# A change to a kernel

A Trainium2 kernel in raw Bass. Each change is traced through the code before it is run; then its result is given, and at the end why.

## The inputs

The reference program's inputs, by name, type and shape:

~~~text
x: float32 [4, 128, 64, 64]
L0_conv_g_w: float32 [64, 128]
L0_conv_g_b: float32 [64]
L0_conv_theta_w: float32 [64, 128]
L0_conv_theta_b: float32 [64]
L0_conv_phi_w: float32 [64, 128]
L0_conv_phi_b: float32 [64]
L0_conv_W_w: float32 [128, 64]
L0_conv_W_b: float32 [128]
L1_conv_Wq: float32 [128, 128]
L1_conv_bq: float32 [128]
L1_conv_Wk: float32 [128, 128]
L1_conv_bk: float32 [128]
L1_conv_Wv: float32 [128, 128]
L1_conv_bv: float32 [128]
~~~

## The kernel

This version passes the check below. Parts that the changes do not touch are left out, as marked.

~~~python
from contextlib import ExitStack
import concourse.bass as bass
from concourse import mybir
ALU = mybir.AluOpType
ACT = mybir.ActivationFunctionType
AX = mybir.AxisListType
F32 = mybir.dt.float32
F32R = mybir.dt.float32r
P = 128
QB = 512
KT = 128
TPG = 2
GC = TPG * QB
SUB = QB // P
HI_BUFS, LO_BUFS = 4, 2
LAG = 2
PIECES_AT = [2 if s in (9, 11) else 1 if s < 14 else 0 for s in range(16)]
TURN_PIECES_AT = [1] * 12 + [2, 2, 0, 0]
TAKE_AT = 2
DEN_AT = 4
RDEN_AT = 6
OUT_AT = 8
FINISH_AT = (9, 7)
PHI_AT, G_AT = 1, 8
K_AT, V_AT = 10, 12
NEXT_Q_AT = 14
DIAG_AT = 14
ROW_AT = 15
POOL_ADDS = (2, 4, 6, 8, 10, 12)
POOL_SPLITS = (3, 5, 8, 10, 13)
class Step:
    def __init__(self, layer, b, i, i_known, prev, nxt, more, blocks, pieces_per_block, turn_pieces):
        self.layer, self.b, self.i, self.prev, self.nxt = layer, b, i, prev, nxt
        self.parity = i_known % 2
        self.g = b * (2 * blocks) + layer * blocks + i
        self.nth = b * blocks + i
        per_image = 2 * blocks * pieces_per_block + turn_pieces
        self.turn = nxt == 1 and layer == 0
        at_turn = b * per_image + blocks * pieces_per_block
        if self.turn:
            self.pieces = at_turn
        elif nxt == layer:
            self.pieces = b * per_image + layer * (blocks * pieces_per_block + turn_pieces) + (i + 1) * pieces_per_block
        else:
            self.pieces = (b + 1) * per_image
        self.next_q = None
        if i_known < blocks - 2:
            self.next_q = (layer, b, i + 2)
        elif more and layer == 1:
            self.next_q = (0, b + 1, i_known + 2 - blocks)
        elif i_known == blocks - 2 and layer == 0:
            self.next_q = (1, b, 0)
        self.kv = layer == 0 and i_known > 0
        self.phi_g = layer == 1 and more
def build(nc, x, wT_theta, b_theta, wT_phi, b_phi, wT_g, b_g, wT_out, b_out,
          wT_q, b_q, w_k, b_k, wT_v, b_v, ident, out):
    B, C, N = x.shape
    IC = wT_theta.shape[1]
    assert C == P and 2 * IC == P and N % (2 * QB) == 0
    BLOCKS = N // QB
    TILES = N // KT
    GROUPS = TILES // TPG
    PIECES = SUB * (N // GC)
    TURN_PIECES = SUB
    PER_IMAGE = 2 * BLOCKS * PIECES + TURN_PIECES
    assert GROUPS == len(PIECES_AT) and sum(PIECES_AT) == PIECES == sum(TURN_PIECES_AT)
    assert BLOCKS == 8 and LAG == 2 and POOL_ADDS[0] > 0 and POOL_ADDS[-1] < GROUPS - 2
    VSTEP = 2 * IC + 2
    TPC = QB // KT
    SCALES = (1.0, float(C) ** -0.5)
    DVE_ADDS = [s for s in range(GROUPS) if s not in POOL_ADDS]
    DVE_SPLITS = [s for s in range(GROUPS) if s not in POOL_SPLITS]
    CONSTS = 19
    KEY_PAIRS = N // GC
    pieces = [(t, kk * GC, GC, kk) for kk in range(KEY_PAIRS) for t in range(SUB)]
    turn_pieces = pieces[:-SUB] + [(t, N - GC, QB, KEY_PAIRS - 1) for t in range(SUB)]
    last_pieces = [(t, N - QB, QB, KEY_PAIRS) for t in range(SUB)]
    with ExitStack() as ctx:
        def sb(name, shape, dt=F32):
            return ctx.enter_context(nc.sbuf_tensor(name, shape, dt))
        def sem(name):
            return ctx.enter_context(nc.semaphore(name))
        mid = nc.dram_tensor("mid", [B, C, N], F32, kind="Internal").ap()
        scores = ctx.enter_context(nc.psum_tensor("scores", [P, 2, GC], F32))
        rough = ctx.enter_context(nc.psum_tensor("rough", [P, GC], F32))
        acc_out = ctx.enter_context(nc.psum_tensor("acc_out", [P, 2, QB], F32))
# ... lines 87 to 92 left out
        mid_new = sb("mid_new", [P, 2, QB])
        x_kv = sb("x_kv", [P, QB])
        x_q = sb("x_q", [P, QB])
        x_res = sb("x_res", [P, QB])
        q_stage = sb("q_stage", [P, QB], F32R)
        q_whole = sb("q_whole", [P, QB])
        qry_a = sb("qry_a", [P, 2, QB], F32R)
        qry_b = sb("qry_b", [P, 2, QB], F32R)
        whole = sb("whole", [P, 2, QB])
        probs = sb("probs", [P, 2, GC])
        probs_hi = sb("probs_hi", [P, HI_BUFS, GC], F32R)
        probs_lo = sb("probs_lo", [P, LO_BUFS, GC], F32R)
        diag = sb("diag", [P, 2, QB], F32R)
        piece_max = sb("piece_max", [P, SUB, KEY_PAIRS + 1])
        query_max = sb("query_max", [P, SUB])
        sums = sb("sums", [P, 2, GC])
        sums_pool = sb("sums_pool", [P, GC])
# ... lines 110 to 116 left out
        wt_phi = sb("wt_phi", [P, P])
        wt_g = sb("wt_g", [P, IC])
# ... lines 119 to 121 left out
        wt_v = sb("wt_v", [P, C])
# ... lines 123 to 128 left out
        TH_B, PHI_B, OUT_B, Q_B, K_B, V_B, K_S = (vec[:, i:i + 1] for i in range(7))
        g_bias = sb("g_bias", [P, 2])
        def first_image(c):
            place = probs if c < BLOCKS // 2 else sums
            return place[:].rearrange("p a (h c) -> p (a h) c", c=QB)[:, c % (BLOCKS // 2)]
# ... lines 134 to 139 left out
        s_xkv = sem("s_xkv")
        s_xq = sem("s_xq")
        s_xres = sem("s_xres")
        p_q, h_q, l_q = sem("p_q"), sem("h_q"), sem("l_q")
        p_phi, h_phi, l_phi = sem("p_phi"), sem("h_phi"), sem("l_phi")
        p_g, h_g, l_g = sem("p_g"), sem("h_g"), sem("l_g")
        h_k, l_k = sem("h_k"), sem("l_k")
        p_v, h_v, l_v = sem("p_v"), sem("h_v"), sem("l_v")
        s_q_hi = sem("s_q_hi")
        s_settled = {nc.gpsimd: sem("s_settled_pool"), nc.sync: sem("s_settled_sp")}
        s_rough = sem("s_rough")
        s_reduced = sem("s_reduced")
        s_qmax = sem("s_qmax")
# ... lines 153 to 170 left out
        s_done = sem("s_done")
        s_mid = sem("s_mid")
        s_stored = sem("s_stored")
        def cols(t, i, n=QB):
            return t[:, bass.ds(i * n, n)] if not isinstance(i, int) else t[:, i * n:(i + 1) * n]
        def image(t, b):
            return t[b] if isinstance(b, int) else t[bass.ds(b, 1)].rearrange("a c n -> (a c) n")
        def settle(eng):
            eng.sem_inc(s_settled[eng], 1)
        def rd(ap):
            return ap.bitcast(F32)
        def g_part(c, lo):
            at = cols(g_vals, c, TPC * VSTEP).rearrange("p (t c) -> p t c", c=VSTEP)
            return at[:, :, IC + 1:2 * IC + 1] if lo else at[:, :, 0:IC]
# ... lines 185 to 190 left out
        def run_layer(eng, b, layer, prev, more, block):
            def step(i, i_known):
                nxt = layer if i_known < BLOCKS - 1 else (1 if layer == 0 else 0 if more else None)
                st = Step(layer, b, i, i_known, layer if i_known else prev, nxt, more,
                          BLOCKS, PIECES, TURN_PIECES)
                block(st)
            step(0, 0)
            with eng.Fori(0, 2) as j:
# ... lines 199 to 202 left out
        def run_all(eng, turn, block):
            run_layer(eng, 0, 0, None, True, block)
            with eng.Fori(0, B - 1) as b:
                turn(b)
                run_layer(eng, b, 1, None, True, block)
                run_layer(eng, b + 1, 0, 1, True, block)
            turn(B - 1)
            run_layer(eng, B - 1, 1, None, False, block)
# ... lines 211 to 220 left out
        def before(st):
            nth = st.nth - 1
            return st.prev, st.g - 1, nth, 1 - st.parity
        def end_of_layer0(b):
            return 0, b * (2 * BLOCKS) + BLOCKS - 1, b * BLOCKS + BLOCKS - 1, 1
        block = ctx.enter_context(nc.Block())
        @block.sync
        def _(sp):
            for h, place in enumerate((probs, sums)):
# ... lines 230 to 252 left out
            def store_mid(b, i, parity):
                settle(sp)
                sp.dma_start(cols(image(mid, b), i), mid_new[:, parity]).then_inc(s_mid, 16)
            def store_out(b, i):
                settle(sp)
                sp.dma_start(cols(image(out, b), i), result[:]).then_inc(s_stored, 16)
            def block_program(st):
                if st.phi_g:
                    sp.wait_ge(p_phi, (st.b + 1) * BLOCKS + st.i)
                    sp.wait_ge(p_g, (st.b + 1) * BLOCKS + st.i)
                    settle(sp)
                    sp.dma_start(x_kv[:], cols(image(x, st.b + 1), st.i)).then_inc(s_xkv, 16)
                if st.next_q:
                    load_q(st.g + 2, *st.next_q)
                if st.prev is not None:
                    sp.wait_ge(s_done, st.g + 2)
                    if st.prev != st.layer:
                        store_out(st.b - 1, BLOCKS - 1)
                    elif st.prev == 1:
                        store_out(st.b, st.i - 1)
                    else:
                        store_mid(st.b, st.i - 1, 1 - st.parity)
                load_residual(st.g, st.layer, st.b, st.i)
            def turn(b):
                _, g, _, parity = end_of_layer0(b)
                load_q(g + 2, 1, b, 1)
                sp.wait_ge(s_done, g + 3)
                store_mid(b, BLOCKS - 1, parity)
# ... lines 281 to 289 left out
        def _(pe):
            mm = nc.tensor.matmul
            def project(place, w, src, done):
                mm(place, w[:], src, start=True, stop=True).then_inc(done, 1)
            def project_keys(place, w, src, done):
                width = w.shape[1]
                for k in range(TPC):
                    last = mm(place[:, k * width:(k + 1) * width], src[:, k * KT:(k + 1) * KT], w[:],
                              start=True, stop=True)
                last.then_inc(done, 1)
            def next_queries(g, layer, place):
                pe.wait_ge(s_xq, 16 * g + 16)
                project(place, (wt_theta, wt_q)[layer], x_q[:], p_q)
            def rough_piece(layer, piece, place):
                t, k0, width, _ = piece
                keys = (phi_a, k_hi)[layer]
                for c in range(0, width, QB):
                    last = mm(place[:, c:c + QB], q_stage[:, t * P:(t + 1) * P],
                              keys[:, k0 + c:k0 + c + QB], start=True, stop=True)
                last.then_inc(s_rough, 1)
            def shift_row(g, parity):
                pe.wait_ge(s_diag, g + 1)
                pe.wait_ge(s_done, g + 1)
                mm(acc_out[:, parity], ones_r[:], diag[:, parity], start=True, stop=True).then_inc(s_row, 1)
            def score_group(layer, g, parity, s):
                pe.wait_ge(s_probs, (g * GROUPS + s) * 2 + 2)
                qa, qb = qry_a[:, parity], qry_b[:, parity]
                for h in range(TPG):
                    k = slice((s * TPG + h) * KT, (s * TPG + h + 1) * KT)
                    place = scores[:, s % 2, h * QB:(h + 1) * QB]
                    if layer == 0:
                        mm(place, phi_a[:, k], qa, start=True, stop=False)
                        last = mm(place, phi_b[:, k], qb, start=False, stop=True)
                    else:
                        mm(place, k_hi[:, k], qa, start=True, stop=False)
                        mm(place, k_lo[:, k], qa, start=False, stop=False)
                        mm(place, k_hi[:, k], qb, start=False, stop=False)
                        last = mm(place, ones_r[:], diag[:, parity], start=False, stop=True)
                last.then_inc(s_scores, 1)
            def value_group(layer, b, g, nth, parity, s):
                if s == 0:
                    pe.wait_ge(s_done, g + 1)
                wait_split(pe, layer, b, nth, s)
                for h in range(TPG):
                    tile = s * TPG + h
                    hi = probs_hi[:, s % HI_BUFS, h * QB:(h + 1) * QB]
                    lo = probs_lo[:, s % LO_BUFS, h * QB:(h + 1) * QB]
                    o = acc_out[:, parity]
                    mm(o, values(layer, tile, False), hi, start=tile == 0, stop=False)
                    mm(o, values(layer, tile, True), hi, start=False, stop=False)
                    last = mm(o, values(layer, tile, False), lo, start=False, stop=tile == TILES - 1)
                last.then_inc(s_used, 1)
# ... lines 342 to 363 left out
            for c in range(BLOCKS):
# ... lines 365 to 369 left out
                if c == 1:
                    pe.wait_ge(h_q, 1)
                if c % TPG == TPG - 1:
                    for t in range(SUB):
                        m = c // TPG * SUB + t
                        pe.wait_ge(s_reduced, max(m, 1))
                        if t == 0:
                            pe.wait_ge(l_phi, c + 2)
                        place = acc_out[:].rearrange("p h c -> p (h c)") if m % 2 else rough[:]
                        rough_piece(0, pieces[m], place)
            shift_row(0, 0)
            pe.wait_ge(s_reduced, PIECES + 1)
            next_queries(1, 0, rough[:, 0:QB])
            pe.wait_ge(s_ones, 4)
            pe.wait_ge(h_g, BLOCKS)
            pe.wait_ge(l_g, BLOCKS + 1)
            def block_program(st):
                run = turn_pieces if st.turn else pieces
                at = TURN_PIECES_AT if st.turn else PIECES_AT
                m = 0
                def piece():
                    nonlocal m
                    if m == 0:
                        pe.wait_ge(h_q, st.g + 2)
                    if st.turn and run[m][0] == 0:
                        pe.wait_ge(h_k, st.b * BLOCKS + (run[m][1] + run[m][2]) // QB)
                    if st.phi_g and st.nxt == 0 and run[m][0] == 0:
                        pe.wait_ge(l_phi, (st.b + 1) * BLOCKS + (run[m][1] + run[m][2]) // QB + 1)
                    if st.phi_g and s == PHI_AT + 1:
                        pe.wait_ge(h_phi, (st.b + 1) * BLOCKS + st.i + 1)
                    if st.phi_g and s == G_AT + 1:
                        pe.wait_ge(h_g, (st.b + 1) * BLOCKS + st.i + 1)
                    if st.kv and s == V_AT + 1:
                        pe.wait_ge(h_v, st.nth)
                    pe.wait_ge(s_reduced, st.pieces + m + 1)
                    rough_piece(st.nxt, run[m], rough[:])
                    m += 1
                for s in range(GROUPS):
                    if s == ROW_AT and st.nxt == 0:
                        shift_row(st.g + 1, 1 - st.parity)
                    if s == 0:
                        pe.wait_ge(l_q, st.g + 1)
                        if st.layer == 0 and st.prev == 1:
                            pe.wait_ge(l_g, (st.b + 1) * BLOCKS + 1)
                        if st.layer == 0:
                            pe.wait_ge(s_row_sb, st.nth + 1)
                        else:
                            pe.wait_ge(s_diag, st.g + 1)
                    score_group(st.layer, st.g, st.parity, s)
                    if st.nxt is not None and at[s]:
                        piece()
                    if st.prev is not None:
                        layer, g, nth, parity = before(st)
                        if s == DEN_AT:
# ... lines 424 to 430 left out
                    elif st.prev is not None:
                        b = st.b if st.prev == st.layer else st.b - 1
                        value_group(st.prev, b, st.g - 1, st.nth - 1, 1 - st.parity, GROUPS + s - LAG)
                    if st.nxt is not None and at[s] == 2:
                        piece()
                    if s in (PHI_AT, G_AT) and st.phi_g:
                        n = (st.b + 1) * BLOCKS + st.i
                        pe.wait_ge(s_reduced, st.pieces + m + 1)
                        if s == PHI_AT:
                            pe.wait_ge(s_xkv, 16 * (n - BLOCKS) + 16)
                            project(rough[:, 0:QB], wt_phi, x_kv[:], p_phi)
                        else:
                            project_keys(rough[:, QB:GC], wt_g, x_kv[:], p_g)
                    if s == V_AT and st.kv:
                        pe.wait_ge(s_reduced, st.pieces + m + 1)
                        pe.wait_ge(s_done, st.g + 2)
                        project_keys(rough[:, QB:GC], wt_v, mid_new[:, 1 - st.parity], p_v)
                    if s == NEXT_Q_AT and st.next_q:
                        pe.wait_ge(s_reduced, st.pieces + PIECES + 1)
                        next_queries(st.g + 2, st.next_q[0], rough[:, 0:QB])
                if st.nxt is None or st.turn:
                    for s in range(GROUPS - LAG, GROUPS):
                        value_group(st.layer, st.b, st.g, st.nth, st.parity, s)
# ... lines 454 to 457 left out
            def turn(b):
                _, g, nth, parity = end_of_layer0(b)
                pe.wait_ge(s_done, g + 3)
                pe.wait_ge(h_k, nth + 1)
                pe.wait_ge(s_reduced, b * PER_IMAGE + (BLOCKS + 1) * PIECES + 1)
                banks = (rough[:, 0:QB], rough[:, QB:GC], acc_out[:, 0], acc_out[:, 1])
                for t, piece in enumerate(last_pieces):
                    rough_piece(1, piece, banks[t])
                pe.wait_ge(s_probs, (g + 1) * (2 * GROUPS) + 4)
                next_queries(g + 2, 1, scores[:, 0, 0:QB])
                project_keys(scores[:, 1, 0:QB], wt_v, mid_new[:, parity], p_v)
                pe.wait_ge(h_q, g + 3)
                pe.wait_ge(h_v, nth + 1)
                pe.wait_ge(l_k, nth + 2)
                pe.wait_ge(l_v, nth + 2)
            run_all(pe, turn, block_program)
        @block.scalar
        def _(act):
            def copy(dst, src, bias=None, scale=1.0):
                if bias is None:
                    return nc.scalar.activation(dst, src, ACT.Copy)
                return nc.scalar.activation(dst, src, ACT.Identity, bias=bias, scale=scale)
            def take_q(g, layer, src, first=False):
                act.wait_ge(p_q, g + 1)
                if not first:
                    act.wait_ge(l_q, g)
                bias = (TH_B, Q_B)[layer]
                copy(q_whole[:], src, bias)
                copy(q_stage[:], src, bias).then_inc(h_q, 1)
            def take_phi(n, c, src):
                act.wait_ge(p_phi, n + 1)
                act.wait_ge(l_phi, n + 1)
                copy(whole[0:IC, 0], src[0:IC], PHI_B[0:IC])
                copy(cols(phi_b, c)[IC:P], src[IC:P], PHI_B[IC:P])
                copy(cols(phi_a, c), src, PHI_B).then_inc(h_phi, 1)
            def take_g(n, c, src):
                act.wait_ge(p_g, n + 1)
                act.wait_ge(l_g, n + 1)
                src = src[:, 0:TPC * IC]
                copy(whole[:, 1, 0:TPC * IC], src)
                copy(g_part(c, False), src.rearrange("p (t c) -> p t c", c=IC)).then_inc(h_g, 1)
            def make_k(n, c, src):
                act.wait_ge(l_k, n + 1)
                copy(cols(k_hi, c), src, K_B, K_S)
                copy(whole[:, 0], src, K_B, K_S).then_inc(h_k, 1)
            def take_v(n, c, src):
                act.wait_ge(p_v, n + 1)
                act.wait_ge(l_v, n + 1)
                copy(whole[:, 1], src)
                copy(cols(v_vals, c), src).then_inc(h_v, 1)
            def shift_to_row(g, nth, parity):
                act.wait_ge(s_row, nth + 1)
                act.wait_ge(l_q, g + 1)
                copy(qry_b[0:IC, parity], acc_out[0:IC, parity]).then_inc(s_row_sb, 1)
            def take_output(layer, g, parity):
                act.wait_ge(s_used, (g + 1) * GROUPS + HI_BUFS)
                act.wait_ge(s_done, g + 2)
                if layer == 0:
                    copy(y_sb[0:IC + 1], acc_out[0:IC + 1, parity]).then_inc(s_y, 1)
                else:
                    copy(o_sb[:], acc_out[:, parity]).then_inc(s_y, 1)
            def exponentials(layer, prev, b, g, nth, s):
                n = g * GROUPS + s
                act.wait_ge(s_scores, n + 1)
                if s < 2:
                    act.wait_ge(s_split, splits_before(layer, b, nth) + s - 1)
                else:
                    wait_split(act, layer, b, nth, s - 2)
                last, blocks = (s - 2) % GROUPS, nth + (1 if s >= 2 else 0)
                if layer == 1 and last in POOL_ADDS:
                    act.wait_ge(s_plus, blocks * len(POOL_ADDS) + POOL_ADDS.index(last) + 1)
                elif layer == 1 or (s < 2 and prev == 1):
                    act.wait_ge(s_added, blocks * len(DVE_ADDS) + DVE_ADDS.index(last) + 1)
                nc.scalar.activation(probs[:, s % 2], scores[:, s % 2], ACT.Exp,
                                     scale=SCALES[layer]).then_inc(s_probs, 1)
                act.wait_ge(s_used, n + 1)
                nc.scalar.activation(probs_hi[:, s % HI_BUFS], scores[:, s % 2], ACT.Exp,
                                     scale=SCALES[layer]).then_inc(s_probs, 1)
            act.wait_ge(s_const, 16 * CONSTS)
            act.wait_ge(s_vec, 2)
            take_q(0, 0, rough[:, 0:QB], first=True)
            for c in range(BLOCKS):
                take_phi(c, c, scores[:, c % 2, 0:QB])
                take_g(c, c, scores[:, c % 2, QB:GC])
            shift_to_row(0, 0, 0)
            take_q(1, 0, rough[:, 0:QB])
            def block_program(st):
                for s in range(GROUPS):
                    if s == ROW_AT and st.nxt == 0:
                        shift_to_row(st.g + 1, st.nth + 1, 1 - st.parity)
                    if s == TAKE_AT and st.prev is not None:
                        layer, g, _, parity = before(st)
                        take_output(layer, g, parity)
                    exponentials(st.layer, st.prev, st.b, st.g, st.nth, s)
                    if st.phi_g:
                        n = (st.b + 1) * BLOCKS + st.i
                        if s == PHI_AT:
                            act.wait_ge(l_k, (st.b + 1) * BLOCKS + 1)
                            take_phi(n, st.i, rough[:, 0:QB])
                        if s == G_AT:
                            act.wait_ge(l_v, (st.b + 1) * BLOCKS + 1)
                            take_g(n, st.i, rough[:, QB:GC])
                    if st.kv:
                        n, c = st.nth - 1, st.i - 1
                        if s == K_AT:
                            act.wait_ge(s_done, st.g + 2)
                            act.wait_ge(l_phi, (st.b + 1) * BLOCKS + 1)
                            act.wait_ge(l_g, (st.b + 1) * BLOCKS + 1)
                            make_k(n, c, mid_new[:, 1 - st.parity])
                        if s == V_AT:
                            take_v(n, c, rough[:, QB:GC])
                    if s == NEXT_Q_AT and st.next_q:
                        take_q(st.g + 2, st.next_q[0], rough[:, 0:QB])
                if st.nxt is None or st.turn:
                    take_output(st.layer, st.g, st.parity)
            def turn(b):
                _, g, nth, parity = end_of_layer0(b)
                act.wait_ge(s_done, g + 3)
                make_k(nth, BLOCKS - 1, mid_new[:, parity])
                take_q(g + 2, 1, scores[:, 0, 0:QB])
                take_v(nth, BLOCKS - 1, scores[:, 1, 0:QB])
            run_all(act, turn, block_program)
        @block.vector
        def _(dve):
            def reduce_piece(n, piece, src):
                t, _, width, place = piece
                dve.wait_ge(s_rough, n + 1)
                nc.vector.reduce_max(piece_max[:, t, place:place + 1], src[:, 0:width], AX.X).then_inc(s_reduced, 1)
            def shift(g, parity, count, places):
                dve.wait_ge(s_reduced, count + 1)
                nc.vector.reduce_max(query_max[:], piece_max[:, :, 0:places], AX.X).then_inc(s_qmax, 1)
                dve.wait_ge(s_qmax, g + 1)
                nc.vector.tensor_tensor(
                    diag[:, parity].rearrange("p (t c) -> p t c", c=P),
                    neg_ident[:].unsqueeze(1).to_broadcast([P, SUB, P]),
                    query_max[:].unsqueeze(2).to_broadcast([P, SUB, P]), ALU.mult).then_inc(s_diag, 1)
            def split(layer, g, s):
                if layer == 0 and s in POOL_SPLITS:
                    return
                n = g * GROUPS + s
                dve.wait_ge(s_probs, 2 * n + 6)
                dve.wait_ge(s_used, n + 3)
                nc.vector.tensor_tensor(probs_lo[:, s % LO_BUFS], probs[:, s % 2], rd(probs_hi[:, s % HI_BUFS]),
                                        ALU.subtract).then_inc(s_split, 1)
            def add(nth, parity, s):
                if s not in DVE_ADDS:
                    return
                k = DVE_ADDS.index(s)
                if k == 0:
                    nc.vector.tensor_copy(sums[:, parity], probs[:, s % 2]).then_inc(s_added, 1)
                    return
                dve.wait_ge(s_added, (nth + 1) * len(DVE_ADDS) + k)
                nc.vector.tensor_tensor(sums[:, parity], sums[:, parity], probs[:, s % 2],
                                        ALU.add).then_inc(s_added, 1)
# ... lines 612 to 627 left out
            def finish(layer, g, nth, parity):
                dve.wait_ge(s_xres, 16 * g + 16)
                if layer == 0:
                    dve.wait_ge(s_wy, nth + 1)
                    dve.wait_ge(s_mid, 16 * nth + 16)
                    src, dst, bias = acc_out[:, parity], mid_new[:, parity], OUT_B
                else:
                    dve.wait_ge(s_norm, g + 1)
                    src, dst, bias = result[:], result[:], V_B
                nc.vector.scalar_tensor_tensor(out=dst, in0=src, scalar=bias, in1=x_res[:],
                                               op0=ALU.add, op1=ALU.add).then_inc(s_done, 1)
# ... lines 639 to 653 left out
            dve.wait_ge(s_small, 1)
            nc.vector.tensor_copy(K_S, rough[:, 0:1]).then_inc(s_vec, 1)
            nc.vector.tensor_tensor(OUT_B, rough[:, QB:QB + 1], vec[:, 7:8], ALU.add).then_inc(s_vec, 1)
            dve.wait_ge(s_vec, 2)
            for m, piece in enumerate(pieces):
                reduce_piece(m, piece, acc_out[:].rearrange("p h c -> p (h c)") if m % 2 else rough[:])
            shift(0, 0, PIECES, KEY_PAIRS)
            def block_program(st):
                run = turn_pieces if st.turn else pieces
                at = TURN_PIECES_AT if st.turn else PIECES_AT
                m = 0
                for s in range(GROUPS):
                    if st.prev is not None:
                        layer, g, nth, parity = before(st)
                        if s == DEN_AT + 1:
                            reciprocals(g, parity)
                        if s == RDEN_AT + 1:
                            normalise(layer, g, nth, parity)
                        if s == FINISH_AT[layer]:
                            finish(layer, g, nth, parity)
                    if s == DIAG_AT and st.nxt is not None and not st.turn:
                        shift(st.g + 1, 1 - st.parity, st.pieces + PIECES, KEY_PAIRS)
                    if st.nxt is not None and at[s]:
                        reduce_piece(st.pieces + m, run[m], rough[:])
                        m += 1
                    if s > 0:
                        split(st.layer, st.g, s - 1)
                        if st.layer == 1:
                            add(st.nth, st.parity, s - 1)
                    elif st.prev is not None:
                        layer, g, nth, parity = before(st)
                        split(layer, g, GROUPS - 1)
                        if layer == 1:
                            add(nth, parity, GROUPS - 1)
                    if st.nxt is not None and at[s] == 2:
                        reduce_piece(st.pieces + m, run[m], rough[:])
                        m += 1
                if st.nxt is None or st.turn:
                    split(st.layer, st.g, GROUPS - 1)
                    if st.layer == 1:
                        add(st.nth, st.parity, GROUPS - 1)
                    reciprocals(st.g, st.parity)
                    normalise(st.layer, st.g, st.nth, st.parity)
                    finish(st.layer, st.g, st.nth, st.parity)
            def turn(b):
                _, g, _, parity = end_of_layer0(b)
                banks = (rough[:, 0:QB], rough[:, QB:GC], acc_out[:, 0], acc_out[:, 1])
                done = b * PER_IMAGE + (BLOCKS + 1) * PIECES
                for t, piece in enumerate(last_pieces):
                    reduce_piece(done + t, piece, banks[t])
                shift(g + 1, 1 - parity, done + TURN_PIECES, KEY_PAIRS + 1)
            run_all(dve, turn, block_program)
        @block.gpsimd
        def _(pool):
            def lo_part(dst, w, hi, done):
                nc.gpsimd.tensor_tensor(dst, w, rd(hi), ALU.subtract).then_inc(done, 1)
            def split_q(g, parity, first=False):
                pool.wait_ge(h_q, g + 1)
                if not first:
                    pool.wait_ge(s_probs, (g - 1) * (2 * GROUPS) + 4)
                    settle(pool)
                nc.gpsimd.tensor_copy(qry_a[:, parity], rd(q_stage[:])).then_inc(s_q_hi, 1)
                lo_part(qry_b[:, parity], q_whole[:], q_stage[:], l_q)
            def split_phi(n, c):
                pool.wait_ge(h_phi, n + 1)
                at = cols(phi_a, c)[0:IC]
                lo_part(at, whole[0:IC, 0], at, l_phi)
# ... lines 721 to 730 left out
            def split(g, s):
                n = g * GROUPS + s
                pool.wait_ge(s_probs, 2 * n + 6)
                pool.wait_ge(s_used, n + 3)
                nc.gpsimd.tensor_tensor(probs_lo[:, s % LO_BUFS], probs[:, s % 2], rd(probs_hi[:, s % HI_BUFS]),
                                        ALU.subtract).then_inc(s_split_pool, 1)
# ... lines 737 to 746 left out
            def add(g, nth, s):
                k = POOL_ADDS.index(s)
                pool.wait_ge(s_probs, (g * GROUPS + s) * 2 + 5)
                if k == 0:
                    settle(pool)
                    nc.gpsimd.tensor_copy(sums_pool[:], probs[:, s % 2]).then_inc(s_plus, 1)
                    return
                pool.wait_ge(s_plus, (nth + 1) * len(POOL_ADDS) + k)
                nc.gpsimd.tensor_tensor(sums_pool[:], sums_pool[:], probs[:, s % 2],
                                        ALU.add).then_inc(s_plus, 1)
# ... lines 757 to 765 left out
            def block_program(st):
                if st.nxt is not None:
                    split_q(st.g + 1, 1 - st.parity)
                if st.prev == 1:
                    _, g, nth, parity = before(st)
                    fold(g, nth, parity)
                for s in range(GROUPS):
                    if s in POOL_ADDS and st.layer == 1:
                        add(st.g, st.nth, s)
                    if s in POOL_SPLITS and st.layer == 0:
                        split(st.g, s)
                    if st.kv:
                        if s == K_AT:
                            split_k(st.nth - 1, st.i - 1)
                        if s == V_AT + 1:
                            split_v(st.nth - 1, st.i - 1)
                    if s == PHI_AT + 1 and st.phi_g:
                        split_phi((st.b + 1) * BLOCKS + st.i, st.i)
                    if s == G_AT and st.phi_g:
                        split_g((st.b + 1) * BLOCKS + st.i, st.i)
                if st.nxt is None:
                    fold(st.g, st.nth, st.parity)
            def turn(b):
                _, _, nth, _ = end_of_layer0(b)
                split_k(nth, BLOCKS - 1)
                split_v(nth, BLOCKS - 1)
            run_all(pool, turn, block_program)
def kernel(x, L0_conv_g_w, L0_conv_g_b, L0_conv_theta_w, L0_conv_theta_b, L0_conv_phi_w, L0_conv_phi_b,
# ... lines 794 to 797 left out
    def turned(w):
        return np.ascontiguousarray(np.asarray(w).T)
    def column(v):
        return np.asarray(v).reshape(-1, 1)
# ... lines 802 to 814 left out
    args = {n: nc.dram_tensor(n, a.shape, mybir.dt.from_np(a.dtype), kind="ExternalInput").ap()
            for n, a in arrays.items()}
    out = nc.dram_tensor("out", arrays["x"].shape, F32, kind="ExternalOutput").ap()
# ... lines 818 to 821 left out
~~~

## The check

Each version is built for the chip and then run in the instruction-level simulator with its race detector on. The run must end, and the outputs must be finite and agree with the reference within bounds. A version can fail by a data race, a semaphore race, a deadlock, NaN or inf, wrong values, a read of memory that it has not written, or a refusal by the build. The simulator fills memory that was never written with NaN and refuses most reads of bytes that still belong to an earlier tile.

## Change 1, to the kernel above

~~~diff
--- before.py
+++ after.py
@@ -14,35 +14,28 @@
 SUB = QB // P
 HI_BUFS, LO_BUFS = 4, 2
 LAG = 2
-PIECES_AT = [2 if s in (9, 11) else 1 if s < 14 else 0 for s in range(16)]
-TURN_PIECES_AT = [1] * 12 + [2, 2, 0, 0]
+PIECES_AT = [3 if s in (6, 8, 10, 12) else 2 if s < 14 else 0 for s in range(16)]
+TURN_PIECES_AT = [2] * 14 + [0, 0]
 TAKE_AT = 2
 DEN_AT = 4
 RDEN_AT = 6
 OUT_AT = 8
 FINISH_AT = (9, 7)
-PHI_AT, G_AT = 1, 8
-K_AT, V_AT = 10, 12
-NEXT_Q_AT = 14
+PHI_AT, G_AT = 8, 10
+K_AT, V_AT = 10, 10
+NEXT_Q_AT = 12
 DIAG_AT = 14
 ROW_AT = 15
-POOL_ADDS = (2, 4, 6, 8, 10, 12)
-POOL_SPLITS = (3, 5, 8, 10, 13)
+POOL_ADDS = (2, 4, 5, 7, 8, 9, 11, 13)
+POOL_SPLITS = (5, 7, 9, 11)
 class Step:
-    def __init__(self, layer, b, i, i_known, prev, nxt, more, blocks, pieces_per_block, turn_pieces):
+    def __init__(self, layer, b, i, i_known, prev, nxt, more, blocks, pieces_per_block):
         self.layer, self.b, self.i, self.prev, self.nxt = layer, b, i, prev, nxt
         self.parity = i_known % 2
         self.g = b * (2 * blocks) + layer * blocks + i
         self.nth = b * blocks + i
-        per_image = 2 * blocks * pieces_per_block + turn_pieces
         self.turn = nxt == 1 and layer == 0
-        at_turn = b * per_image + blocks * pieces_per_block
-        if self.turn:
-            self.pieces = at_turn
-        elif nxt == layer:
-            self.pieces = b * per_image + layer * (blocks * pieces_per_block + turn_pieces) + (i + 1) * pieces_per_block
-        else:
-            self.pieces = (b + 1) * per_image
+        self.pieces = (self.g + 1) * pieces_per_block
         self.next_q = None
         if i_known < blocks - 2:
             self.next_q = (layer, b, i + 2)
@@ -60,10 +53,8 @@
     BLOCKS = N // QB
     TILES = N // KT
     GROUPS = TILES // TPG
-    PIECES = SUB * (N // GC)
-    TURN_PIECES = SUB
-    PER_IMAGE = 2 * BLOCKS * PIECES + TURN_PIECES
-    assert GROUPS == len(PIECES_AT) and sum(PIECES_AT) == PIECES == sum(TURN_PIECES_AT)
+    PIECES = SUB * BLOCKS
+    assert GROUPS == len(PIECES_AT) and sum(PIECES_AT) == PIECES == sum(TURN_PIECES_AT) + SUB
     assert BLOCKS == 8 and LAG == 2 and POOL_ADDS[0] > 0 and POOL_ADDS[-1] < GROUPS - 2
     VSTEP = 2 * IC + 2
     TPC = QB // KT
@@ -71,10 +62,8 @@
     DVE_ADDS = [s for s in range(GROUPS) if s not in POOL_ADDS]
     DVE_SPLITS = [s for s in range(GROUPS) if s not in POOL_SPLITS]
     CONSTS = 19
-    KEY_PAIRS = N // GC
-    pieces = [(t, kk * GC, GC, kk) for kk in range(KEY_PAIRS) for t in range(SUB)]
-    turn_pieces = pieces[:-SUB] + [(t, N - GC, QB, KEY_PAIRS - 1) for t in range(SUB)]
-    last_pieces = [(t, N - QB, QB, KEY_PAIRS) for t in range(SUB)]
+    pieces = [(t, c) for c in range(BLOCKS) for t in range(SUB)]
+    last_pieces = pieces[-SUB:]
     with ExitStack() as ctx:
         def sb(name, shape, dt=F32):
             return ctx.enter_context(nc.sbuf_tensor(name, shape, dt))
@@ -103,7 +92,7 @@
         probs_hi = sb("probs_hi", [P, HI_BUFS, GC], F32R)
         probs_lo = sb("probs_lo", [P, LO_BUFS, GC], F32R)
         diag = sb("diag", [P, 2, QB], F32R)
-        piece_max = sb("piece_max", [P, SUB, KEY_PAIRS + 1])
+        piece_max = sb("piece_max", [P, SUB, BLOCKS])
         query_max = sb("query_max", [P, SUB])
         sums = sb("sums", [P, 2, GC])
         sums_pool = sb("sums_pool", [P, GC])
@@ -192,7 +181,7 @@
             def step(i, i_known):
                 nxt = layer if i_known < BLOCKS - 1 else (1 if layer == 0 else 0 if more else None)
                 st = Step(layer, b, i, i_known, layer if i_known else prev, nxt, more,
-                          BLOCKS, PIECES, TURN_PIECES)
+                          BLOCKS, PIECES)
                 block(st)
             step(0, 0)
             with eng.Fori(0, 2) as j:
@@ -223,6 +212,9 @@
             return st.prev, st.g - 1, nth, 1 - st.parity
         def end_of_layer0(b):
             return 0, b * (2 * BLOCKS) + BLOCKS - 1, b * BLOCKS + BLOCKS - 1, 1
+        def two_banks(m):
+            return cols(rough, m % 2)
+        four_banks = (rough[:, 0:QB], rough[:, QB:GC], acc_out[:, 0], acc_out[:, 1])
         block = ctx.enter_context(nc.Block())
         @block.sync
         def _(sp):
@@ -301,12 +293,9 @@
                 pe.wait_ge(s_xq, 16 * g + 16)
                 project(place, (wt_theta, wt_q)[layer], x_q[:], p_q)
             def rough_piece(layer, piece, place):
-                t, k0, width, _ = piece
+                t, c = piece
                 keys = (phi_a, k_hi)[layer]
-                for c in range(0, width, QB):
-                    last = mm(place[:, c:c + QB], q_stage[:, t * P:(t + 1) * P],
-                              keys[:, k0 + c:k0 + c + QB], start=True, stop=True)
-                last.then_inc(s_rough, 1)
+                mm(place, q_stage[:, t * P:(t + 1) * P], cols(keys, c), start=True, stop=True).then_inc(s_rough, 1)
             def shift_row(g, parity):
                 pe.wait_ge(s_diag, g + 1)
                 pe.wait_ge(s_done, g + 1)
@@ -370,13 +359,11 @@
                 if c == 1:
                     pe.wait_ge(h_q, 1)
                 if c % TPG == TPG - 1:
-                    for t in range(SUB):
-                        m = c // TPG * SUB + t
-                        pe.wait_ge(s_reduced, max(m, 1))
-                        if t == 0:
-                            pe.wait_ge(l_phi, c + 2)
-                        place = acc_out[:].rearrange("p h c -> p (h c)") if m % 2 else rough[:]
-                        rough_piece(0, pieces[m], place)
+                    pe.wait_ge(l_phi, c + 2)
+                    for m in range((c - 1) * SUB, (c + 1) * SUB):
+                        if m >= SUB:
+                            pe.wait_ge(s_reduced, m - SUB + 2)
+                        rough_piece(0, pieces[m], four_banks[m % SUB])
             shift_row(0, 0)
             pe.wait_ge(s_reduced, PIECES + 1)
             next_queries(1, 0, rough[:, 0:QB])
@@ -384,28 +371,27 @@
             pe.wait_ge(h_g, BLOCKS)
             pe.wait_ge(l_g, BLOCKS + 1)
             def block_program(st):
-                run = turn_pieces if st.turn else pieces
                 at = TURN_PIECES_AT if st.turn else PIECES_AT
+                free_bank = acc_out[:, 1 - st.parity]
                 m = 0
                 def piece():
                     nonlocal m
+                    t, c = pieces[m]
                     if m == 0:
                         pe.wait_ge(h_q, st.g + 2)
-                    if st.turn and run[m][0] == 0:
-                        pe.wait_ge(h_k, st.b * BLOCKS + (run[m][1] + run[m][2]) // QB)
-                    if st.phi_g and st.nxt == 0 and run[m][0] == 0:
-                        pe.wait_ge(l_phi, (st.b + 1) * BLOCKS + (run[m][1] + run[m][2]) // QB + 1)
-                    if st.phi_g and s == PHI_AT + 1:
-                        pe.wait_ge(h_phi, (st.b + 1) * BLOCKS + st.i + 1)
-                    if st.phi_g and s == G_AT + 1:
-                        pe.wait_ge(h_g, (st.b + 1) * BLOCKS + st.i + 1)
-                    if st.kv and s == V_AT + 1:
-                        pe.wait_ge(h_v, st.nth)
-                    pe.wait_ge(s_reduced, st.pieces + m + 1)
-                    rough_piece(st.nxt, run[m], rough[:])
+                    if t == 0 and st.turn:
+                        pe.wait_ge(h_k, st.b * BLOCKS + c + 1)
+                    if t == 0 and st.layer == 1 and st.nxt == 0:
+                        pe.wait_ge(l_phi, (st.b + 1) * BLOCKS + c + 2)
+                    pe.wait_ge(s_reduced, st.pieces + m)
+                    rough_piece(st.nxt, pieces[m], two_banks(m))
                     m += 1
                 for s in range(GROUPS):
                     if s == ROW_AT and st.nxt == 0:
+                        if st.next_q:
+                            pe.wait_ge(h_q, st.g + 3)
+                        elif st.kv:
+                            pe.wait_ge(h_v, st.nth)
                         shift_row(st.g + 1, 1 - st.parity)
                     if s == 0:
                         pe.wait_ge(l_q, st.g + 1)
@@ -416,8 +402,9 @@
                         else:
                             pe.wait_ge(s_diag, st.g + 1)
                     score_group(st.layer, st.g, st.parity, s)
-                    if st.nxt is not None and at[s]:
-                        piece()
+                    if st.nxt is not None:
+                        for _ in range(min(at[s], 2)):
+                            piece()
                     if st.prev is not None:
                         layer, g, nth, parity = before(st)
                         if s == DEN_AT:
@@ -431,23 +418,26 @@
                     elif st.prev is not None:
                         b = st.b if st.prev == st.layer else st.b - 1
                         value_group(st.prev, b, st.g - 1, st.nth - 1, 1 - st.parity, GROUPS + s - LAG)
-                    if st.nxt is not None and at[s] == 2:
+                    if st.nxt is not None and at[s] == 3:
                         piece()
-                    if s in (PHI_AT, G_AT) and st.phi_g:
+                    if s == PHI_AT and st.phi_g:
                         n = (st.b + 1) * BLOCKS + st.i
-                        pe.wait_ge(s_reduced, st.pieces + m + 1)
-                        if s == PHI_AT:
-                            pe.wait_ge(s_xkv, 16 * (n - BLOCKS) + 16)
-                            project(rough[:, 0:QB], wt_phi, x_kv[:], p_phi)
-                        else:
-                            project_keys(rough[:, QB:GC], wt_g, x_kv[:], p_g)
+                        pe.wait_ge(s_xkv, 16 * (n - BLOCKS) + 16)
+                        pe.wait_ge(s_done, st.g + 2)
+                        project(free_bank, wt_phi, x_kv[:], p_phi)
+                    if s == G_AT and st.phi_g:
+                        pe.wait_ge(h_phi, (st.b + 1) * BLOCKS + st.i + 1)
+                        project_keys(free_bank, wt_g, x_kv[:], p_g)
                     if s == V_AT and st.kv:
-                        pe.wait_ge(s_reduced, st.pieces + m + 1)
                         pe.wait_ge(s_done, st.g + 2)
-                        project_keys(rough[:, QB:GC], wt_v, mid_new[:, 1 - st.parity], p_v)
+                        project_keys(free_bank, wt_v, mid_new[:, 1 - st.parity], p_v)
                     if s == NEXT_Q_AT and st.next_q:
-                        pe.wait_ge(s_reduced, st.pieces + PIECES + 1)
-                        next_queries(st.g + 2, st.next_q[0], rough[:, 0:QB])
+                        pe.wait_ge(s_done, st.g + 2)
+                        if st.kv:
+                            pe.wait_ge(h_v, st.nth)
+                        if st.phi_g:
+                            pe.wait_ge(h_g, (st.b + 1) * BLOCKS + st.i + 1)
+                        next_queries(st.g + 2, st.next_q[0], free_bank)
                 if st.nxt is None or st.turn:
                     for s in range(GROUPS - LAG, GROUPS):
                         value_group(st.layer, st.b, st.g, st.nth, st.parity, s)
@@ -459,10 +449,9 @@
                 _, g, nth, parity = end_of_layer0(b)
                 pe.wait_ge(s_done, g + 3)
                 pe.wait_ge(h_k, nth + 1)
-                pe.wait_ge(s_reduced, b * PER_IMAGE + (BLOCKS + 1) * PIECES + 1)
-                banks = (rough[:, 0:QB], rough[:, QB:GC], acc_out[:, 0], acc_out[:, 1])
+                pe.wait_ge(s_reduced, (g + 2) * PIECES - SUB + 1)
                 for t, piece in enumerate(last_pieces):
-                    rough_piece(1, piece, banks[t])
+                    rough_piece(1, piece, four_banks[t])
                 pe.wait_ge(s_probs, (g + 1) * (2 * GROUPS) + 4)
                 next_queries(g + 2, 1, scores[:, 0, 0:QB])
                 project_keys(scores[:, 1, 0:QB], wt_v, mid_new[:, parity], p_v)
@@ -542,6 +531,7 @@
             shift_to_row(0, 0, 0)
             take_q(1, 0, rough[:, 0:QB])
             def block_program(st):
+                free_bank = acc_out[:, 1 - st.parity]
                 for s in range(GROUPS):
                     if s == ROW_AT and st.nxt == 0:
                         shift_to_row(st.g + 1, st.nth + 1, 1 - st.parity)
@@ -551,12 +541,12 @@
                     exponentials(st.layer, st.prev, st.b, st.g, st.nth, s)
                     if st.phi_g:
                         n = (st.b + 1) * BLOCKS + st.i
-                        if s == PHI_AT:
+                        if s == PHI_AT + 1:
                             act.wait_ge(l_k, (st.b + 1) * BLOCKS + 1)
-                            take_phi(n, st.i, rough[:, 0:QB])
-                        if s == G_AT:
+                            take_phi(n, st.i, free_bank)
+                        if s == G_AT + 1:
                             act.wait_ge(l_v, (st.b + 1) * BLOCKS + 1)
-                            take_g(n, st.i, rough[:, QB:GC])
+                            take_g(n, st.i, free_bank)
                     if st.kv:
                         n, c = st.nth - 1, st.i - 1
                         if s == K_AT:
@@ -564,10 +554,10 @@
                             act.wait_ge(l_phi, (st.b + 1) * BLOCKS + 1)
                             act.wait_ge(l_g, (st.b + 1) * BLOCKS + 1)
                             make_k(n, c, mid_new[:, 1 - st.parity])
-                        if s == V_AT:
-                            take_v(n, c, rough[:, QB:GC])
-                    if s == NEXT_Q_AT and st.next_q:
-                        take_q(st.g + 2, st.next_q[0], rough[:, 0:QB])
+                        if s == V_AT + 1:
+                            take_v(n, c, free_bank)
+                    if s == NEXT_Q_AT + 1 and st.next_q:
+                        take_q(st.g + 2, st.next_q[0], free_bank)
                 if st.nxt is None or st.turn:
                     take_output(st.layer, st.g, st.parity)
             def turn(b):
@@ -580,12 +570,12 @@
         @block.vector
         def _(dve):
             def reduce_piece(n, piece, src):
-                t, _, width, place = piece
+                t, c = piece
                 dve.wait_ge(s_rough, n + 1)
-                nc.vector.reduce_max(piece_max[:, t, place:place + 1], src[:, 0:width], AX.X).then_inc(s_reduced, 1)
-            def shift(g, parity, count, places):
-                dve.wait_ge(s_reduced, count + 1)
-                nc.vector.reduce_max(query_max[:], piece_max[:, :, 0:places], AX.X).then_inc(s_qmax, 1)
+                nc.vector.reduce_max(piece_max[:, t, c:c + 1], src, AX.X).then_inc(s_reduced, 1)
+            def shift(g, parity):
+                dve.wait_ge(s_reduced, (g + 1) * PIECES + 1)
+                nc.vector.reduce_max(query_max[:], piece_max[:], AX.X).then_inc(s_qmax, 1)
                 dve.wait_ge(s_qmax, g + 1)
                 nc.vector.tensor_tensor(
                     diag[:, parity].rearrange("p (t c) -> p t c", c=P),
@@ -656,10 +646,9 @@
             nc.vector.tensor_tensor(OUT_B, rough[:, QB:QB + 1], vec[:, 7:8], ALU.add).then_inc(s_vec, 1)
             dve.wait_ge(s_vec, 2)
             for m, piece in enumerate(pieces):
-                reduce_piece(m, piece, acc_out[:].rearrange("p h c -> p (h c)") if m % 2 else rough[:])
-            shift(0, 0, PIECES, KEY_PAIRS)
+                reduce_piece(m, piece, four_banks[m % SUB])
+            shift(0, 0)
             def block_program(st):
-                run = turn_pieces if st.turn else pieces
                 at = TURN_PIECES_AT if st.turn else PIECES_AT
                 m = 0
                 for s in range(GROUPS):
@@ -672,10 +661,11 @@
                         if s == FINISH_AT[layer]:
                             finish(layer, g, nth, parity)
                     if s == DIAG_AT and st.nxt is not None and not st.turn:
-                        shift(st.g + 1, 1 - st.parity, st.pieces + PIECES, KEY_PAIRS)
-                    if st.nxt is not None and at[s]:
-                        reduce_piece(st.pieces + m, run[m], rough[:])
-                        m += 1
+                        shift(st.g + 1, 1 - st.parity)
+                    if st.nxt is not None:
+                        for _ in range(min(at[s], 2)):
+                            reduce_piece(st.pieces + m, pieces[m], two_banks(m))
+                            m += 1
                     if s > 0:
                         split(st.layer, st.g, s - 1)
                         if st.layer == 1:
@@ -685,8 +675,8 @@
                         split(layer, g, GROUPS - 1)
                         if layer == 1:
                             add(nth, parity, GROUPS - 1)
-                    if st.nxt is not None and at[s] == 2:
-                        reduce_piece(st.pieces + m, run[m], rough[:])
+                    if st.nxt is not None and at[s] == 3:
+                        reduce_piece(st.pieces + m, pieces[m], two_banks(m))
                         m += 1
                 if st.nxt is None or st.turn:
                     split(st.layer, st.g, GROUPS - 1)
@@ -697,11 +687,9 @@
                     finish(st.layer, st.g, st.nth, st.parity)
             def turn(b):
                 _, g, _, parity = end_of_layer0(b)
-                banks = (rough[:, 0:QB], rough[:, QB:GC], acc_out[:, 0], acc_out[:, 1])
-                done = b * PER_IMAGE + (BLOCKS + 1) * PIECES
                 for t, piece in enumerate(last_pieces):
-                    reduce_piece(done + t, piece, banks[t])
-                shift(g + 1, 1 - parity, done + TURN_PIECES, KEY_PAIRS + 1)
+                    reduce_piece((g + 2) * PIECES - SUB + t, piece, four_banks[t])
+                shift(g + 1, 1 - parity)
             run_all(dve, turn, block_program)
         @block.gpsimd
         def _(pool):
~~~

### Trace

1. The diff, in order:
   - Constants: more pieces per slot. `PHI_AT, G_AT = 8, 10`, `V_AT` 12→10, `NEXT_Q_AT` 14→12, and new `POOL_ADDS` and `POOL_SPLITS`.
   - `Step.pieces` becomes `(g + 1) * pieces_per_block`; `PIECES = SUB * BLOCKS`; pieces become `(t, c)`, one bank wide.
   - `piece_max` grows to 8 places. `two_banks` and `four_banks` name halves of `rough` and `acc_out`.
   - PE: `rough_piece`, the prologue loop, the waits in `piece`, `shift_row` guards, and the projections moved from `rough` to `free_bank = acc_out[:, 1 - st.parity]`.
   - ACT: `take_phi`, `take_g`, `take_v`, `take_q` read `free_bank` one slot later than the PE slot.
   - DVE: `reduce_piece`, `shift`, and the loops match the new pieces. Pool is affected only through constants.

2. Counts. `PIECES_AT` gives 14 × 2 + 4 = 32 = 4 × 8. `TURN_PIECES_AT` gives 28, and 28 + 4 = 32. Cumulative pieces on PE after s = 5, 6, 8, 10, 12, 13 are 12, 15, 20, 25, 30, 32. The last two pieces, m = 30 and 31, run at s = 13. `POOL_ADDS[-1] = 13 < 14`, so the assertion holds. `piece_max` grows by 4 × 3 × 4 = 48 bytes per partition.

3. Are the `rough` halves protected? The old prologue wait `max(m, 1)` implies a starting value of 1, so global piece n leaves `s_reduced` at n + 2. A new piece waits `st.pieces + m` = n, which means piece n-2 is reduced. That is the previous user of the same half, as 32 is even. For g = 0: m = 0 is n = 32 and waits 32, reached by piece 30. The prologue's m = 4 waits 2, piece 0; m = 31 waits 29, piece 27. These agree with `four_banks[m % SUB]`. The turn's wait of `(g + 2) * PIECES - SUB + 1` covers all earlier pieces, closing both halves.

4. The first four prologue pieces drop the wait on `s_reduced >= 1`. For `rough`, `pe.wait_ge(h_q, 1)` comes first, and `take_q` waited `s_vec >= 2`, after DVE's reads of `rough`. The instruction that gives the starting increment is not printed, so any earlier use of `acc_out` is undecided here.

5. Does `free_bank` clash with the previous block's output? `turn` on PE waits `s_done >= g + 3` for block g's finish, so `s_done >= st.g + 2` means block g-1 is finished. PHI at s = 8 and V at s = 10 wait for it. `finish` runs on DVE at s = 7 (layer 1) or s = 9 (layer 0), fed by PE slots no later than s = 8 where printed. Its order is satisfiable. G waits `h_phi`, which follows ACT's last read of the phi projection. NEXT_Q waits `h_v` or `h_g`, and `shift_row` waits `h_q >= st.g + 3`. The bank reuse is ordered. The lines of `denominators` and `out_projection` are left out.

6. Can the new slots deadlock? In layer 1, pool reaches `split_phi` at s = 9 after `add(9)`; ACT gives `h_phi` at s = 9 after `exponentials(9)`, which needs only `add(7)`. Pool then stops in `split_g` at s = 10 until ACT's `take_g` at s = 11. `exponentials(11)` needs `add(9)`, already issued before it. In layer 0, `split(11)` on pool precedes `split_v`, and waits for `exponentials(11)`, which ACT issues before `take_v`. PE at s = 12 waits `h_v` from ACT s = 11, whose scores PE issued at s = 11. No cycle appears. The last two slots, 14 and 15, remain on DVE in both splits and adds, as the `s < 2` branch needs.

7. Key readiness: at the layer 1 to 0 boundary, c = 7 begins at m = 28, s = 12. It waits `l_phi >= (b+1)*8 + 9`, produced by `split_phi` at pool s = 9. At the layer turn, c = 6 is m = 24 at s = 12 and needs `h_k >= b*8 + 7`, made by `make_k` at s = 10. Both are reachable.

8. The removed block must be listed with its waits. Old NEXT_Q had `pe.wait_ge(s_reduced, st.pieces + PIECES + 1)`, meaning that every piece of this step had been reduced before `p_q` was raised. That wait is gone. Besides guarding `rough`, it stood with the projection behind every piece's read of `q_stage` in PE's order. Question: what now orders the piece matmuls' reads of `q_stage` before `take_q(st.g + 2)` overwrites it?

9. During step g, `piece` waits `h_q >= g + 2` once, so `q_stage` holds the queries of g + 1. Every piece reads `q_stage[:, t * P:(t + 1) * P]`. PE order is:
   - s = 12: `score_group`, pieces to m = 29, then `next_queries`, raising `p_q` to g + 3.
   - s = 13: `score_group(13)`, raising `s_scores`, then pieces m = 30 and 31 (t = 2, 3), still reading `q_stage` columns 256 to 511.

   ACT at s = 13 runs `exponentials(13)` and then `take_q(st.g + 2, ...)`, whose `copy(q_stage[:], src, bias)` writes all 512 columns.

10. ACT's waits before that write are tested one at a time.
   - `s_scores >= n + 1`: met by `score_group(13)`, which precedes the two pieces.
   - `s_used >= n + 1`: the values of group 9, used at PE s = 11.
   - `wait_split` for s = 11: its body is hidden, but the split of slot 11 itself waits only for `s_probs` and `s_used`. DVE issues its split of 11 at s = 12, before reducing m = 30.
   - The layer 1 wait is `s_plus` for add 11, which follows `s_probs` only.
   - `p_q >= g + 3`: met at s = 12.
   - `l_q >= g + 2`: the pool split of the queries of g + 1, done at the start of the step.

   None implies m = 30 or 31. If DVE is late, PE sits at `s_reduced >= st.pieces + 30` while ACT may already write. The two-exponential delay is time, not an order. The engines are independent streams ordered only by semaphores, per the Trainium skill's architecture page.

11. First occurrence: step 0 with g = 0, `next_q = (0, 0, 2)`. Pieces n = 62 and 63 read queries of block 1 while ACT writes queries of block 2. The later `pe.wait_ge(h_q, st.g + 3)` at s = 15 comes after both pieces and orders nothing between them. In the prologue, `next_queries(1, ...)` still waits `s_reduced >= PIECES + 1`, so that place closes.

12. Weighing: bank reuse, counts and slot dependencies close where printed; the prologue's first use of `acc_out` stays open. The `q_stage` write-after-read is unordered on every schedule from the first steady step, and the race detector should report it before any wrong value matters. Forecast: a data race between PE's pieces at s = 13 and ACT's `take_q`.

Verdict before the run: it fails with a data race (chance of passing: 8 in 100).

### Result

The version failed with a data race.

~~~text
RaceCondition: Single-core race (core 0)
WRITE(q_stage) without proper synchronization with prior op READ(q_stage) which is PE instruction #231, but this WRITE is only synchronized with PE instructions through #230.
Prior Instruction I-1032 :  PE Matmult wait:S[s_reduced]>=62 out=[dt.float32@rough_set:[[1024, 128], [1, 512]]] in=[dt.float32r@phi_a_set+3584:[[4096, 128], [1, 512]], dt.float32r@q_stage_set+256:[[512, 128], [1, 128]]] start_tensor_calc=True stop_tensor_calc=True tile_size=(128, 128) tile_position=(0, 0)  update:S[s_rough]++1
Current Instruction I-11897 : ACT Activation out=[dt.float32r@q_stage_set:[[512, 128], [1, 512]]] in=[dt.float32@acc_out_set+512:[[1024, 128], [1, 512]], dt.float32@vec_set:[[8, 128], [1, 1]], 1, 0] func=ActivationFunctionType.Identity  update:S[h_q]++1
~~~

## Trying a fix

Steps 8 to 11 found this fault. The unsynchronised READ, PE #231 with `wait:S[s_reduced]>=62` and `q_stage_set+256`, is piece m = 30 of g = 0 at s = 13; the WRITE is ACT's `take_q`. A repair must raise `p_q` after pieces 30 and 31; `NEXT_Q_AT` sets that order.

~~~diff
--- before.py
+++ after.py
@@ -24,5 +24,5 @@
 PHI_AT, G_AT = 8, 10
 K_AT, V_AT = 10, 10
-NEXT_Q_AT = 12
+NEXT_Q_AT = 13
 DIAG_AT = 14
 ROW_AT = 15
~~~

At s = 13 PE issues pieces 30 and 31 before `next_queries`, so `p_q` follows every `q_stage` read, and ACT copies at s = 14. The new risk is the shorter way to PE's `h_q` wait at s = 15; `exponentials(14)` needs only scores 14 and work of slot 12, so no cycle appears. `turn` already projects after its pieces. Left-out lines, and a later race that this one hid, remain the main doubt. Chance of passing: 77 in 100.

The patched version passed the check.

The pass confirms the new order for the check; the patched version was not run on a chip. The patch cures the fault by PE order, keeps one buffer and gives up one of the two slots that the projection had gained. `turn` needs no mending. Forecast: "A repair must raise `p_q`" is too strict, since a wait of ACT on `s_rough` for pieces 30 and 31 before it writes `q_stage` would also order the write (not run). The reason given for "every `q_stage` read" covers PE's reads only; Pool's read is held by the wait of `take_q` on `l_q`. That slot 12 suffices rests partly on the left-out `wait_split`.

## Why change 1 failed

The deciding rule is that engines run in parallel and only semaphores order them, as the Trainium skill's architecture page states.

In the passing kernel the last piece ran at s = 13 and the projection at s = 14, behind `pe.wait_ge(s_reduced, st.pieces + PIECES + 1)`.

On a chip ACT could therefore overwrite queries that PE still reads, if PE is held at the piece's wait (not run).

The trace in hindsight. The forecast was right. Step 9 decided it, with step 10 testing ACT's waits.

- Step 3, "the previous user of the same half": for n = 32 the last piece on that half is piece 28, because piece 30 used `acc_out`, and `next_queries(1, 0, rough[:, 0:QB])` used the half after it. The waits on `s_reduced` and, at m = 0, on `h_q` still cover both. For n = 33 it is piece 29, which the wait on `s_reduced` covers too. The first two pieces after a turn likewise follow piece n-4 on their half.
- Step 4, "drop the wait on `s_reduced >= 1`": m = 2 and 3 waited 2 and 3.
- Step 6, "needs only `add(7)`": `exponentials(9)` also waits `s_scores`, `wait_split` and `s_used`.
- Step 10, "DVE issues its split of 11": in layer 0, slot 11 is in `POOL_SPLITS`, so Pool does it. "follows `s_probs` only": add 11 also waits `s_plus`.

Steps 4, 5, 6 and 10 leaned on left-out lines. The patched version's pass settles the doubts of steps 4 and 5 for the check, and that of step 6 for the projection at s = 13; the message settles that of step 10.

To carry over. When the work that lets a buffer be refilled moves to an earlier slot, list the reads of the buffer's old contents on every engine, and check for each engine that a wait of the writer, directly or through other waits, reaches the last of them.
